# A change to a kernel

A Trainium2 kernel in Tile. Each change is traced through the code before it is run; then its result is given, and at the end why.

## The inputs

From the reference program:

~~~python
kernel_name = 'mk_flamingo_gated_d2_seqx_r4_b9f3e1'
~~~

The reference program's inputs, by name, type and shape:

~~~text
x: float32 [32, 112, 256]
ctx_512: float32 [32, 375, 128]
g_xattn: float32 [2]
g_ffn: float32 [2]
L0_xattn_Wq: float32 [256, 256]
L0_xattn_bq: float32 [256]
L0_xattn_Wk: float32 [128, 256]
L0_xattn_bk: float32 [256]
L0_xattn_Wv: float32 [128, 256]
L0_xattn_bv: float32 [256]
L0_xattn_Wo: float32 [256, 256]
L0_xattn_bo: float32 [256]
L0_ffn_wf: float32 [256, 256]
L0_ffn_uf: float32 [256, 256]
L0_ffn_bf: float32 [256]
L0_ffn_wi: float32 [256, 256]
L0_ffn_ui: float32 [256, 256]
L0_ffn_bi: float32 [256]
L0_ffn_wc: float32 [256, 256]
L0_ffn_uc: float32 [256, 256]
L0_ffn_bc: float32 [256]
L0_ffn_wo: float32 [256, 256]
L0_ffn_uo: float32 [256, 256]
L0_ffn_bo: float32 [256]
L0_ffn_in_c: float32 [256]
L1_xattn_Wq: float32 [256, 1024]
L1_xattn_Wk: float32 [128, 1024]
L1_xattn_Wv: float32 [128, 1024]
L1_xattn_Wo: float32 [1024, 256]
L1_xattn_bo: float32 [256]
L1_ffn_centroids: float32 [64, 256]
L1_ffn_expert_biases: float32 [64]
L1_ffn_Ws_up: float32 [256, 128]
L1_ffn_Ws_down: float32 [128, 256]
L1_ffn_W_up: float32 [64, 256, 128]
L1_ffn_W_down: float32 [64, 128, 256]
~~~

## The kernel

This version passes the check below. Parts that the changes do not touch are left out, as marked.

~~~python
from collections import deque
from contextlib import ExitStack
import concourse.bass as bass
import concourse.tile as tile
from concourse import mybir
from concourse._compat import with_exitstack
from concourse.masks import make_identity
F32 = mybir.dt.float32
F32R = mybir.dt.float32r
BF = mybir.dt.bfloat16
I32 = mybir.dt.int32
AF = mybir.ActivationFunctionType
ALU = mybir.AluOpType
AX = mybir.AxisListType
ET = mybir.EngineType
PSUM = bass.MemoryType.PSUM
DRAM = bass.MemoryType.DRAM
B, S, D = 32, 112, 256
# ... lines 19 to 21 left out
G = 4
NG = B // G
GT = G * S
INNER = 1024
E, F, TOPK = 64, 128, 8
# ... lines 27 to 30 left out
NT = (B * S * TOPK - E) // 128 + E
# ... lines 32 to 34 left out
NROW = 836
@with_exitstack
def flamingo_kernel(ctx: ExitStack, tc: tile.TileContext, a: dict, out: bass.AP):
    nc = tc.nc
    const = ctx.enter_context(tc.tile_pool(name="const", bufs=1))
    small = ctx.enter_context(tc.tile_pool(name="small", bufs=4))
    dram = ctx.enter_context(tc.tile_pool(name="dram", bufs=1, space=DRAM))
    ident = const.tile([128, 128], F32, tag="ident", name="ident")
    make_identity(nc, ident)
    cols = const.tile([128, 14], F32, tag="cols", name="cols")
    nc.sync.dma_start(cols, a["cols"])
    rows = const.tile([S, NROW], F32, tag="rows", name="rows")
    nc.scalar.dma_start(rows, a["rows"].partition_broadcast(S))
    tg = const.tile([S, 4], F32, tag="tg", name="tg")
    nc.scalar.activation(tg, rows[:, R_G : R_G + 4], AF.Tanh)
    xd = dram.tile([B, S, D], F32, tag="xd", name="xd")
    x2d = dram.tile([B, S, D], F32, tag="x2d", name="x2d")
    def inverse_std(var, n, tag):
        v = small.tile([S, n], F32, tag="rs_v", name=f"rs_v_{tag}")
# ... lines 54 to 75 stand in the diff
        if scale is None:
            nc.scalar.copy(hi, src)
            nc.vector.tensor_tensor(lo, src, hi.bitcast(F32), ALU.subtract)
        else:
            nc.scalar.activation(hi, src, AF.Copy, scale=scale)
            nc.vector.scalar_tensor_tensor(lo, src, scale, hi.bitcast(F32), ALU.mult, ALU.subtract)
    class Fill:
        def __init__(self, *names):
            self.queues = {n: deque() for n in names}
            self.order = deque(names)
        def add(self, name, pieces):
            self.queues[name].append(pieces)
        def one(self, name):
            q = self.queues[name]
            while q:
                try:
                    next(q[0])
                    return True
                except StopIteration:
                    q.popleft()
            return False
        def step(self, n=1, name=None):
            for _ in range(n):
                if name:
                    self.one(name)
                    continue
                for _ in range(len(self.order)):
                    self.order.rotate(-1)
                    if self.one(self.order[-1]):
                        break
        def drain(self, name=None):
            names = [name] if name else self.order
            while any(self.queues[m] for m in names):
                for m in names:
                    self.one(m)
# ... lines 111 to 115 left out
    line = const.tile([128, 128], F32, tag="line", name="line")
# ... lines 117 to 119 left out
    before = const.tile([S, S], BF, tag="before", name="before")
# ... lines 121 to 130 left out
    ybuf = dram.tile([B * S * TOPK, D], F32, tag="ybuf", name="ybuf")
    xTd = dram.tile([NG, 128, 2, GT], F32, tag="xTd", name="xTd")
# ... lines 133 to 143 left out
    def route(g, x4, pool, psum):
        mv, rstd = yield from row_stats(x4, f"e{g}")
        row = pool.tile([S, G, XR], F32, tag="row", name=f"row_{g}", bufs=2)
        for j in range(G):
            nc.vector.tensor_scalar(
                row[:, j, :D], x4[:, j, :], mv[:, j, 0:1], rstd[:, j : j + 1],
                ALU.subtract, ALU.mult,
# ... lines 151 to 170 left out
        rest = pool.tile([S, G, E], F32, tag="rest", name=f"rest_{g}")
# ... lines 172 to 175 left out
        nc.vector.tensor_tensor(
            biased, aff, rows[:, R_EB : R_EB + E].unsqueeze(1).to_broadcast([S, G, E]), ALU.add
        )
        for j in range(G):
            top = small.tile([S, TOPK], F32, tag="top", name=f"top_{g}_{j}")
            nc.vector.max(top, biased[:, j, :])
            nc.vector.match_replace(rest[:, j, :], top, biased[:, j, :], REPLACED)
            yield
        nc.vector.tensor_tensor(mask, rest, biased, ALU.not_equal)
# ... lines 185 to 187 left out
        def line_tile(name, dtype=F32, shape=(1, E), bufs=1):
            return small.tile(list(shape), dtype, tag=name, name=f"{name}_{g}", bufs=bufs)
# ... lines 190 to 196 left out
        nc.vector.tensor_scalar(up, routing["count"], 127.0, None, ALU.add)
# ... lines 198 to 205 left out
        nc.vector.tensor_tensor(new, routing["col"], col, ALU.subtract)
# ... lines 207 to 211 left out
        nc.vector.scalar_tensor_tensor(past, ti, end, past, ALU.is_ge, ALU.add)
# ... lines 213 to 216 left out
        nc.vector.tensor_scalar(m3[:, 0], blocks, 128.0, None, ALU.mult)
        nc.vector.tensor_copy(m3[:, 1], off)
        nc.vector.tensor_tensor(m3[:, 2], pc[:1, 3, :], routing["blocks"], ALU.subtract)
        nc.vector.scalar_tensor_tensor(m3[:, 2], m3[:, 2], 128.0, off, ALU.mult, ALU.subtract)
        has = line_tile("has")
        nc.vector.tensor_tensor(has, routing["blocks"], blocks, ALU.is_gt)
        nc.vector.tensor_tensor(has, has, m3[:, 2], ALU.mult)
        routing["off"] = line_tile("off", bufs=2)
        nc.vector.tensor_tensor(routing["off"], has, off, ALU.add)
# ... lines 226 to 230 left out
        nc.tensor.matmul(pr, before, mask, start=False, stop=False, **kw)
# ... lines 232 to 242 left out
        slot = pool.tile([S, G, E], F32, tag="rest", name=f"slot_{g}")
        by = [p3[:, i, :].unsqueeze(1).to_broadcast([S, G, E]) for i in range(3)]
        nc.vector.tensor_tensor(slot, rank, by[0], ALU.is_ge)
        nc.vector.tensor_tensor(slot, slot, by[2], ALU.mult)
        nc.vector.tensor_tensor(rank, rank, by[1], ALU.add)
        yield
        nc.vector.tensor_tensor(slot, slot, rank, ALU.add)
        nc.vector.scalar_tensor_tensor(slot, slot, 1.0, mask, ALU.add, ALU.mult)
# ... lines 251 to 255 left out
        for j in range(G):
            for k in range(TOPK):
                junk = small.tile([S, E], F32, tag="junk", name=f"junk_{g}_{j}_{k}", bufs=2)
                nc.vector.scalar_tensor_tensor(
                    junk, slot[:, j, :], row[:, j, C_POS + k : C_POS + k + 1], aff[:, j, :],
                    ALU.is_equal, ALU.mult, accum_out=w[:, j, k : k + 1],
# ... lines 262 to 265 left out
        nc.vector.tensor_scalar(w, w, 1.0, None, ALU.add)
        nc.vector.reciprocal(w, w)
        tot = small.tile([S, G], F32, tag="wtot", name=f"wtot_{g}")
        nc.vector.tensor_reduce(tot, w, AX.X, ALU.add)
        yield
        nc.vector.tensor_scalar(tot, tot, 1e-8, None, ALU.add)
        nc.vector.reciprocal(tot, tot)
        nc.vector.tensor_tensor(
            row[:, :, C_W : C_W + TOPK], w, tot.unsqueeze(2).to_broadcast([S, G, TOPK]), ALU.mult
        )
        pos = pool.tile([S, G, TOPK], I32, tag="pos", name=f"pos_{g}", bufs=2)
        nc.vector.tensor_scalar(pos, row[:, :, C_POS : C_POS + TOPK], -1.0, None, ALU.add)
        tc.keep_in_program_order(
            nc.vector.tensor_scalar(row[:, :, C_TOK], tok0, float(g * GT * TOPK), None, ALU.add)
        )
        yield
        for j in range(G):
            for k in range(TOPK):
                scatter(
                    "x", xbuf, bass.IndirectOffsetOnAxis(ap=pos[:, j, k : k + 1], axis=0),
                    row[:, j, :], None,
                )
            yield
    qkd = [dram.tile([4, 128, 2, G, DC], F32, tag=f"qkd{i}", name=f"qkd{i}") for i in range(2)]
    wvod = [dram.tile([128, NH, D], F32, tag=f"wvod{i}", name=f"wvod{i}") for i in range(2)]
    xTd0 = dram.tile([B, 128, 2, S], F32, tag="xTd0", name="xTd0")
    kd = [dram.tile([6, 2, 128, LKP], BF, tag=f"kd{i}", name=f"kd{i}") for i in range(2)]
# ... lines 293 to 298 stand in the diff
            pool = ph.enter_context(tc.tile_pool(name="a0", bufs=2))
            ps_s = ph.enter_context(tc.tile_pool(name="ps_s0", bufs=2, space=PSUM))
# ... lines 301 to 306 stand in the diff
            def load_x(g):
                x4s[g] = pool.tile([S, G, D], F32, tag="x4", name=f"x4_{g}", bufs=3)
                nc.sync.dma_start(x4s[g], a["x"][g * G : (g + 1) * G].rearrange("b s d -> s b d"))
            cTs = {}
            def load_context(b):
                raw = pool.tile([DC, LKP], F32, tag="raw", name=f"raw0_{b}", bufs=2)
                nc.sync.dma_start(raw, a["ctxT"][:, b, :])
                cT = [pool.tile([DC, LKP], F32R, tag=f"cT{i}", name=f"c0T{i}_{b}") for i in range(2)]
                nc.gpsimd.tensor_copy(cT[0], raw)
                nc.gpsimd.tensor_tensor(cT[1], raw, cT[0].bitcast(F32), ALU.subtract)
                cTs[b] = cT
            load_context(0)
            load_x(0)
            def weights(name, n, width, split_up, queue=nc.sync, pool=wp):
                raw = pool.tile([128, n, width], F32, tag=name, name=f"{name}_raw")
                queue.dma_start(raw, a[name].rearrange("(c p) m -> p c m", p=128))
                if not split_up:
                    return raw
                parts = [wp.tile([128, n, width], F32R, tag=f"{name}{i}", name=f"{name}_{i}") for i in range(2)]
                split(parts[0], parts[1], raw)
                return parts
            wk = weights("wk0", 1, D, True)
            wq = weights("wq0", 2, D, False)
# ... lines 330 to 338 stand in the diff
            qcols = wp.tile([128, 2], F32, tag="qcols", name="qcols")
            nc.vector.tensor_scalar(qcols, cols[:, C_BQ : C_BQ + 2], 0.25, None, ALU.mult)
            identb = wp.tile([S, S], BF, tag="identb", name="identb")
            nc.vector.tensor_copy(identb, ident[:S, :S])
            gbo = wp.tile([S, D], F32, tag="gbo0", name="gbo0")
            pb = psum([S, D], "pb")
            for c in range(2):
                bv = pool.tile([128, S], F32, tag="bv", name=f"bv{c}")
                nc.vector.tensor_scalar(
                    bv, ones[:, :S], cols[:, C_BV + c : C_BV + c + 1], None, ALU.mult
                )
                nc.tensor.matmul(pb, bv, wo[:, c, :], start=(c == 0), stop=(c == 1))
            nc.vector.tensor_tensor(gbo, pb, rows[:, R_BO0 : R_BO0 + D], ALU.add)
            nc.vector.tensor_scalar(gbo, gbo, tg[:, 0:1], None, ALU.mult)
            pad = wp.tile([128, XR], F32, tag="pad", name="pad")
            nc.vector.memset(pad, 0.0)
            nc.vector.memset(pad[:, C_TOK : C_TOK + 1], NONE)
            def clear(b):
                i0, i1 = b * NT // B, (b + 1) * NT // B
                tc.keep_in_program_order(
                    nc.sync.dma_start(
                        xbuf[i0 * 128 : i1 * 128].rearrange("(n p) r -> p n r", p=128),
                        pad.unsqueeze(1).to_broadcast([128, i1 - i0, XR]),
# ... lines 362 to 367 stand in the diff
                t = wp.tile([RP + 3, 8, LKP], BF, tag=f"kstack{i}", name=f"kstack{i}")
                nc.gpsimd.memset(t[RP:], 1.0)
                kbufs.append(t)
            kstacks, qstacks, vs = {}, {}, {}
            def three(hi_mid_lo, src, bias, name):
                p = hi_mid_lo
                n = src.shape[-1]
                rest = pool.tile([128, n], F32, tag=f"rest{n}", name=f"rest_{name}", bufs=1)
                nc.scalar.activation(p[0], src, AF.Identity, bias=bias)
                nc.vector.scalar_tensor_tensor(rest, src, bias, p[0], ALU.add, ALU.subtract)
                nc.vector.tensor_copy(p[1], rest)
                nc.vector.tensor_tensor(p[2], rest, p[1], ALU.subtract)
            def stack_keys(b, half):
                t = kbufs[(2 * b + half) % NK]
                nc.sync.dma_start(
                    t[:RP].rearrange("p h n -> p (h n)"),
                    kd[b % 2][:, half].rearrange("s (d h) n -> s d (h n)", h=8),
# ... lines 385 to 395 left out
            def keys_values(b):
                cT = cTs.pop(b)
# ... lines 398 to 409 left out
                    yield
                for s0, n in ((0, 3), (3, 2), (5, 1)):
                    nc.sync.dma_start(
                        kd[b % 2][s0 : s0 + n].rearrange("s c p n -> p (s c) n"),
                        kp[:, :n].rearrange("p s c n -> p (s c) n"),
                    )
                v_ = pool.tile([128, NKC, D], F32, tag="v", name=f"v_{b}", bufs=3)
                for k0, k1 in ((0, 2), (2, 3)):
                    pv = psum([128, k1 - k0, D], f"pv_{b}_{k0}")
                    n = CH[k0]
                    for kc in range(k0, k1):
                        for i, (u, v) in enumerate(((0, 0), (0, 1), (1, 0))):
                            nc.tensor.matmul(
                                pv[:n, kc - k0], cT[u][:, kc * 128 : kc * 128 + n], wv[v][:, 0, :],
                                start=(i == 0), stop=(i == 2),
                            )
# ... lines 426 to 442 stand in the diff
                    for j in range(G):
                        nc.tensor.transpose(
                            pt[:, j * S : (j + 1) * S], xn[:, j, c * 128 : (c + 1) * 128],
                            ident[:S, :S],
                        )
                    nc.scalar.copy(xT[:, c, :], pt)
                    yield
                qp = pool.tile([128, 2, 3, GT], BF, tag="qp", name=f"qp_{g}", bufs=1)
                for c in range(2):
                    pq = psum([128, GT], f"pq0_{g}_{c}")
                    for kc in range(2):
                        nc.tensor.matmul(
                            pq, wq[:, kc, c * 128 : (c + 1) * 128], xT[:, kc, :],
# ... lines 456 to 469 stand in the diff
                    state[:, m, :], ones[:, :S], cols[:, C_INC + m : C_INC + m + 1], 2.0,
# ... lines 471 to 493 stand in the diff
                        nc.tensor.transpose(
                            pt[:, j, c, :], xn[:, j, c * 128 : (c + 1) * 128], ident[:S, :S]
                        )
                nc.vector.tensor_copy(xT, pt)
                for j in range(2):
                    nc.sync.dma_start(xTd0[t0 + j], xT[:, j])
                yield
                def advance(gates, c, new):
                    nc.vector.scalar_tensor_tensor(
                        gates[:, 0, :], gates[:, 1, :], 1.0, gates[:, 0, :], ALU.add, ALU.mult
                    )
                    nc.vector.scalar_tensor_tensor(
                        gates[:, 2, :], gates[:, 2, :], 1.0, c, ALU.add, ALU.mult
                    )
                    nc.vector.scalar_tensor_tensor(
                        new, gates[:, 2, :], 0.5, gates[:, 0, :], ALU.mult, ALU.add
                    )
                pending = None
                for j in range(2):
                    t = t0 + j
                    c = rec["c"]
                    new = rp.tile([128, 2, S], F32, tag="c", name=f"c_{t}", bufs=2)
                    for m in range(2):
                        pg = ps_g.tile([128, 3, S], F32, tag="g", name=f"pg_{t}_{m}")
                        for q in range(3):
                            cs = slice(q * D + m * 128, q * D + m * 128 + 128)
                            for k in range(2):
                                nc.tensor.matmul(
                                    pg[:, q, :], wg[:, k, cs], xT[:, j, k, :],
# ... lines 523 to 527 left out
                        for q in range(3):
                            cs = slice(q * D + m * 128, q * D + m * 128 + 128)
                            for k in range(2):
                                nc.tensor.matmul(
                                    pg[:, q, :], ug[:, k, cs], c[:, k, :],
                                    start=False, stop=(q == 2 and k == 1), skip_group_check=True,
                                )
                        if m:
                            rec["c"] = new
                        gates = rp.tile([128, 3, S], F32, tag="gates", name=f"gates_{t}_{m}", bufs=2)
# ... lines 538 to 586 left out
                            nc.sync.dma_start(
                                wvod[i][:, 4 * hg + odd : 4 * hg + 4 : 2], f[i].bitcast(F32)
                            )
            nmaxs, pus, pTs, accs = {}, {}, {}, {}
            def scores(b, h):
                half = h // 8
                if h % 8 == 0:
                    nmaxs[b, half] = small.tile([S, 8], F32, tag="nmax", name=f"nmax0_{b}_{half}")
                ps = ps_s.tile([S, LKP], F32, tag="s", name=f"ps0_{b}_{h}")
                nc.tensor.matmul(
                    ps, qstacks[b, half][:RP, h % 8], kstacks[b, half][:RP, h % 8],
                    start=True, stop=True,
                )
                nc.vector.tensor_reduce(
                    nmaxs[b, half][:, h % 8 : h % 8 + 1], ps[:, :LKV], AX.X, ALU.max, negate=True
                )
            def maxima(b, half):
# ... lines 604 to 614 stand in the diff
                nc.scalar.copy(mT, pm)
                for s in range(3):
                    nc.sync.dma_start(
                        qstacks[b, half][RP + s : RP + s + 1],
                        mT[8 * s : 8 * s + 8],
                    )
            def exponentials(b, hq, kc):
                half = hq // 2
                n = CH[kc]
                n1 = min(LKP - kc * 128, 128)
                pt = ps_t.tile([128, GT], F32, tag="t", name=f"pt0_{b}_{hq}_{kc}")
                for j in range(4):
                    h = hq % 2 * 4 + j
                    nc.tensor.matmul(
                        pt[:n1, j * S : (j + 1) * S],
                        kstacks[b, half][:, h, kc * 128 : kc * 128 + n1],
                        qstacks[b, half][:, h], start=True, stop=True,
# ... lines 632 to 635 left out
                if kc == 1:
                    accs[b, hq] = pool.tile([128, GT], F32, tag="acc", name=f"acc_{b}_{hq}", bufs=5)
                    nc.gpsimd.tensor_tensor(accs[b, hq], pTs[b, hq, 0], pT, ALU.add)
                elif kc == 2:
                    nc.gpsimd.tensor_tensor(accs[b, hq][:n], accs[b, hq][:n], pT[:n], ALU.add)
            def attend(b, half, kc):
# ... lines 642 to 652 left out
                for q in range(2):
                    pTs.pop((b, 2 * half + q, kc))
            def finish(b):
                u = pool.tile([128, 4, S], F32, tag="usb", name=f"usb_{b}", bufs=1)
                nc.scalar.copy(u, pus.pop(b).rearrange("p a r s -> p (a r) s"))
                pz = psum([128, GT], f"pz_{b}")
                for q in range(4):
                    nc.tensor.matmul(
                        pz[32 * q : 32 * q + 32], ones[:, :32], accs.pop((b, q)),
# ... lines 662 to 670 left out
                inv = small.tile([S, NH], F32, tag="inv", name=f"inv0_{b}")
# ... lines 672 to 682 left out
                for r in range(2):
                    nc.vector.tensor_tensor(
                        o[:, :, :, r], puT[:, :, r, :, r],
                        invs[:, :, :, r].unsqueeze(3).to_broadcast([S, 2, 4, 16]), ALU.mult,
                    )
                yield
                yield
                poT = psum([128, 2, S], f"poT_{b}")
                of = o.rearrange("s a i r d -> s a (i r d)")
                for c in range(2):
                    nc.tensor.transpose(poT[:, c], of[:, c], ident[:S, :S])
                oT = pool.tile([128, 2, S], F32, tag="oT", name=f"oT_{b}", bufs=1)
                nc.scalar.copy(oT, poT)
                yield
                po = psum([S, D], f"po0_{b}")
                for c in range(2):
                    nc.tensor.matmul(po, oT[:, c], wo[:, c, :], start=(c == 0), stop=(c == 1))
                xb = x4s[b // G][:, b % G, :]
# ... lines 701 to 711 stand in the diff
                stack_queries(0, half)
            load_context(2)
            run(keys_values(1))
            for half in range(2):
                stack_keys(1, half)
                stack_queries(1, half)
            load_x(1)
            for h in range(16):
# ... lines 720 to 725 stand in the diff
            for b in range(B):
                clear(b)
                if b + 3 < B:
                    load_context(b + 3)
                if b + 2 < B:
# ... lines 731 to 746 stand in the diff
                    if s % 2 and s > 1:
                        attend(b, half if s % 6 > 1 else 0, kc - 1 if s % 6 > 1 else 2)
                    if s == 1 and b:
                        attend(b - 1, 1, 2)
                        later.append(finish(b - 1))
                    if s % 6 == 5 and b + 1 < B:
                        later.append(maxima(b + 1, half))
# ... lines 754 to 759 stand in the diff
                        if b % G == 2:
                            fill.drain("queries")
                        for i in range(2):
                            stack_keys(b + 2, i)
                            stack_queries(b + 2, i)
            attend(B - 1, 1, 2)
            for it in later:
# ... lines 767 to 772 stand in the diff
                next(last)
            def rest():
                fill.drain()
                run(last)
            return rest, rec
    def recurrence_output(g, pool, psum, w, x4):
        wot, cterm = w
        xT = pool.tile([128, G, 2, S], F32, tag="xn", name=f"xTo_{g}", bufs=1)
        nc.sync.dma_start(xT, xTd0[g * G : (g + 1) * G].rearrange("b p c s -> p b c s"))
        for j in range(G):
            po = psum([S, D], f"ph_{g}_{j}")
            for k in range(2):
                nc.tensor.matmul(po, xT[:, j, k, :], wot[:, k, :], start=(k == 0), stop=(k == 1))
            h = pool.tile([S, D], F32, tag="h0", name=f"h0_{g}_{j}", bufs=1)
            nc.vector.tensor_tensor(h, po, cterm, ALU.add)
            nc.scalar.activation(h, h, AF.Tanh)
            nc.vector.scalar_tensor_tensor(
                x4[:, j, :], h, tg[:, 2:3], x4[:, j, :], ALU.mult, ALU.add
            )
            yield
    def attention1(rest, rec, rec_pools):
        with ExitStack() as ph:
            wp = ph.enter_context(tc.tile_pool(name="wvo", bufs=1))
            wvo = [wp.tile([128, NH, D], F32R, tag=f"wvo{i}", name=f"wvo{i}") for i in range(2)]
            gbo = wp.tile([S, D], F32, tag="gbo", name="gbo")
            nc.vector.tensor_scalar(gbo, rows[:, R_BO1 : R_BO1 + D], tg[:, 1:2], None, ALU.mult)
            wot = wp.tile([128, 2, D], F32, tag="wot", name="wot")
            cterm = wp.tile([S, D], F32, tag="cterm", name="cterm")
            cpool = ph.enter_context(tc.tile_pool(name="c1", bufs=2))
            xgs, xTs, cts, qks, qs = {}, {}, {}, {}, {}
            def context(b):
                raw = cpool.tile([DC, LKP], F32, tag="rawT", name=f"rawT_{b}", bufs=1)
                nc.sync.dma_start(raw, a["ctxT"][:, b, :])
                rawn = cpool.tile([KC, NKC, DC], F32, tag="rawN", name=f"rawN_{b}", bufs=1)
# ... lines 807 to 809 left out
                for t, r in ((cT, raw), (cN, rawn)):
                    nc.gpsimd.tensor_copy(t[0], r)
                    nc.gpsimd.tensor_tensor(t[1], r, t[0].bitcast(F32), ALU.subtract)
                cts[b] = (cT, cN)
            def load_x(g):
                xgs[g] = cpool.tile([S, G, D], F32, tag="xg", name=f"xg_{g}")
# ... lines 816 to 822 left out
            uot = cpool.tile([128, 2, D], F32, tag="qk0", name="uot")
            nc.sync.dma_start(uot, a["uot"].rearrange("(c p) m -> p c m", p=128))
            nc.vector.tensor_scalar(uot, uot, 0.5, None, ALU.mult)
# ... lines 826 to 832 left out
            rest()
            cfin = wp.tile([128, 2, S], F32, tag="cfin", name="cfin")
            nc.vector.tensor_copy(cfin, rec["c"])
            rec_pools.close()
            pool = ph.enter_context(tc.tile_pool(name="a1", bufs=2))
            rpool = ph.enter_context(tc.tile_pool(name="route", bufs=1))
            ps_s = ph.enter_context(tc.tile_pool(name="ps_s", bufs=3, space=PSUM))
            ps_t = ph.enter_context(tc.tile_pool(name="ps_t", bufs=2, space=PSUM))
            ps_m = ph.enter_context(tc.tile_pool(name="ps_m", bufs=1, space=PSUM))
            ps_o = ph.enter_context(tc.tile_pool(name="ps_o", bufs=1, space=PSUM))
            def psum_t(shape, name):
                return ps_t.tile(shape, F32, tag="t", name=name)
            fill = deque()
            def step(n=1):
                for _ in range(n):
                    while fill:
                        try:
                            next(fill[0])
                            break
                        except StopIteration:
                            fill.popleft()
            def prepare(g):
                x4 = xgs[g]
                yield from recurrence_output(g, pool, psum_t, (wot, cterm), x4)
                mv, rstd = yield from row_stats(x4, f"a{g}")
                xn = pool.tile([S, G, D], F32, tag="xn", name=f"xn_{g}", bufs=1)
                for j in range(G):
                    nc.vector.tensor_scalar(
                        xn[:, j, :], x4[:, j, :], mv[:, j, 0:1], rstd[:, j : j + 1],
                        ALU.subtract, ALU.mult,
                    )
                    yield
                nc.gpsimd.tensor_tensor(
                    x4, x4, gbo.unsqueeze(1).to_broadcast([S, G, D]), ALU.add
                )
                xT = [pool.tile([128, 2, GT], F32R, tag=f"xT{i}", name=f"xT{i}_{g}") for i in range(2)]
                for c in range(2):
                    pt = psum_t([128, GT], f"ptn_{g}_{c}")
                    for j in range(G):
                        nc.tensor.transpose(
                            pt[:, j * S : (j + 1) * S], xn[:, j, c * 128 : (c + 1) * 128],
# ... lines 874 to 878 left out
            def queries(k, j):
                w, xT = qks[k], xTs[k // 4]
                pq = ps_m.tile([128, GT], F32, tag="m", name=f"pq_{k}_{j}")
                n = 0
                for u, v in ((0, 0), (0, 1), (1, 0)):
                    for c in range(2):
                        nc.tensor.matmul(
                            pq, w[u][:, c, j, :], xT[v][:, c, :], start=(n == 0), stop=(n == 5)
                        )
                        n += 1
                q = [pool.tile([128, GT], F32R, tag=f"q{i}", name=f"q{i}_{k}_{j}", bufs=7) for i in range(2)]
                split(q[0], q[1], pq)
                qs[k, j] = q
            po = {}
            class Item:
                def __init__(self, n):
# ... lines 895 to 898 left out
                    self.nmax = small.tile([S, 4], F32, tag="nmax", name=f"nmax_{n}")
                    self.tot = small.tile([S, 4], F32, tag="tot", name=f"tot_{n}")
                    self.inv = small.tile([S, 4], F32, tag="inv", name=f"inv_{n}")
                    self.pT = {}
                def scores(self, j):
# ... lines 904 to 908 left out
                    nc.vector.tensor_reduce(
                        self.nmax[:, j : j + 1], ps[:, :LKV], AX.X, ALU.max, negate=True
                    )
                    nc.scalar.activation(
                        self.p[:, j, :LKV], ps[:, :LKV], AF.Exp,
                        bias=self.nmax[:, j : j + 1], accum_out=self.tot[:, j : j + 1],
                    )
                def normalise(self, j0):
                    js = slice(j0, j0 + 2)
                    nc.vector.reciprocal(self.inv[:, js], self.tot[:, js])
                    nc.vector.tensor_scalar(
                        self.p[:, j0, :LKV], self.p[:, j0, :LKV], self.inv[:, j0 : j0 + 1],
                        None, ALU.mult,
# ... lines 922 to 949 left out
                def output(self):
# ... lines 951 to 963 left out
                    if self.hg == 3:
                        xb = xgs[self.g][:, self.b4, :]
                        nc.vector.scalar_tensor_tensor(xb, o, tg[:, 1:2], xb, ALU.mult, ALU.add)
                        if self.b4 == 3:
# ... lines 968 to 971 left out
                            fill.append(route(self.g, xgs[self.g], rpool, psum_t))
# ... lines 973 to 975 left out
            nc.vector.tensor_tensor(cterm, pc, rows[:, R_BOF : R_BOF + D], ALU.add)
            for _ in prepare(0):
                pass
            for j in range(4):
                queries(0, j)
# ... lines 981 to 985 left out
            N = 16 * NG
            for n in range(N):
                it, prev = items[n], items.pop(n - 1, None)
                nx = items[n + 1] = Item(n + 1) if n + 1 < N else None
                g, hg, b4, k = it.g, it.hg, it.b4, it.k
                if b4 == 0 and k + 1 < 4 * NG:
                    load_qk(k + 1)
                if hg == 1 and b4 == 0 and g + 1 < NG:
                    load_x(g + 1)
                if hg == 2 and b4 == 0 and g + 1 < NG:
                    fill.appendleft(prepare(g + 1))
                if n % 16 >= 12 and it.b + 5 < B:
# ... lines 998 to 1003 left out
                step(2)
                it.transpose(0)
                it.transpose(1)
                if k + 1 < 4 * NG and b4 < 3:
                    queries(k + 1, b4)
                    if b4 == 2:
                        queries(k + 1, 3)
# ... lines 1011 to 1014 left out
                step(1)
# ... lines 1016 to 1019 left out
                step(1)
# ... lines 1021 to 1024 left out
            while fill:
                step()
    def experts():
        with ExitStack() as ph:
            wp = ph.enter_context(tc.tile_pool(name="we", bufs=1))
            resident = ExitStack()
            w = resident.enter_context(tc.tile_pool(name="wres", bufs=1)).tile(
# ... lines 1032 to 1036 left out
            sh = wp.tile([S, B, D], F32, tag="sh", name="sh")
# ... lines 1038 to 1045 left out
            nc.vector.tensor_scalar(slot1, slot1, 1.0, None, ALU.add)
            wcol = wp.tile([1, NT], I32, tag="wcol", name="wcol")
            ps_t = ph.enter_context(tc.tile_pool(name="ps_te", bufs=2, space=PSUM))
            ps_u = ph.enter_context(tc.tile_pool(name="ps_u", bufs=3, space=PSUM))
            ps_y = ph.enter_context(tc.tile_pool(name="ps_y", bufs=3, space=PSUM))
# ... lines 1051 to 1062 left out
            with tc.tile_pool(name="sh", bufs=2) as pool:
                for g in range(NG):
# ... lines 1065 to 1070 left out
            def column(i, engine):
                return nc.values_load(
                    wcol[:1, i : i + 1], engines=(engine,), min_val=0, max_val=(E - 1) * 512,
# ... lines 1074 to 1084 left out
            def transpose(i, pool):
                t = tiles[i]
                t["wu"] = pool.tile([128, 2, F], F32, tag="wu", name=f"wu_{i}")
                nc.scalar.copy(
                    t["wu"].rearrange("p c f -> p (c f)"),
                    wflat[:, bass.ds(column(i, ET.Activation), 2 * F)],
# ... lines 1091 to 1096 left out
            def up(i, pool):
# ... lines 1098 to 1108 left out
                for m, src in enumerate((xr[:, C_W : C_W + TOPK], k8)):
                    nc.vector.scalar_tensor_tensor(
                        junk[:, m], xr[:, C_POS : C_POS + TOPK], slot1[:, i : i + 1], src,
                        ALU.is_equal, ALU.mult, accum_out=t["wd"][:, m : m + 1],
                    )
                t["to"] = pool.tile([128, 1], I32, tag="to", name=f"to_{i}", bufs=8)
                nc.vector.tensor_scalar(
                    t["to"], t["wd"][:, 1:2], xr[:, C_TOK : C_TOK + 1], None, ALU.add
                )
            def down(i, pool):
                t = tiles.pop(i)
                py = ps_y.tile([128, D], F32, tag="y", name=f"py_{i}")
                nc.tensor.matmul(
                    py, t["h"], wflat[:, bass.ds(column(i, ET.PE) + 2 * F, D)], start=True, stop=True
# ... lines 1123 to 1126 left out
                else:
                    nc.vector.tensor_scalar(y, py, t["wd"][:, 0:1], None, ALU.mult)
                scatter(
                    "y", ybuf, bass.IndirectOffsetOnAxis(ap=t["to"], axis=0), y, None,
                    bounds_check=B * S * TOPK - 1, oob_is_err=False,
                )
            with tc.tile_pool(name="e", bufs=3) as pool:
# ... lines 1134 to 1147 left out
            with tc.tile_pool(name="ec", bufs=4) as pool:
                for b in range(B):
                    if b % G == 0:
                        g = b // G
                        x4 = pool.tile([S, G, D], F32, tag="x4", name=f"x4c_{g}", bufs=2)
                        nc.sync.dma_start(
                            x4, x2d[g * G : (g + 1) * G].rearrange("b s d -> s b d")
                        )
                    yb = pool.tile([S, TOPK, D], F32, tag="yb", name=f"yb_{b}")
                    (nc.sync if b % 2 else nc.scalar).dma_start(
                        yb,
                        ybuf[b * S * TOPK : (b + 1) * S * TOPK].rearrange("(s k) d -> s k d", k=TOPK),
                    )
                    yr = pool.tile([S, D], F32, tag="yr", name=f"yr_{b}", bufs=2)
                    nc.vector.tensor_reduce(yr, yb.rearrange("s k d -> s d k"), AX.X, ALU.add)
                    nc.vector.tensor_tensor(yr, yr, sh[:, b, :], ALU.add)
                    xb = x4[:, b % G, :]
                    nc.vector.scalar_tensor_tensor(xb, yr, tg[:, 3:4], xb, ALU.mult, ALU.add)
                    if b % G == G - 1:
                        nc.gpsimd.dma_start(
                            out[g * G : (g + 1) * G].rearrange("b s d -> s b d"), x4
                        )
# ... lines 1170 to 1177 stand in the diff
    import numpy as np
    import concourse.bacc as bacc
    from concourse.bass_utils import run_bass_kernel_spmd as run
    i = {k: np.asarray(v) for k, v in inputs.items()}
    def col(*names):
        return [i[n].reshape(2, 128).T for n in names]
    turned = np.arange(D).reshape(2, 8, 16).transpose(0, 2, 1).reshape(D)
    ctxT = np.zeros((DC, B, LKP), np.float32)
    ctxT[:, :, :LKV] = i["ctx_512"].transpose(2, 0, 1)
    arrays = {
        "x": i["x"],
        "ctxT": ctxT,
        "ctx": i["ctx_512"],
        "cols": np.concatenate(
            [i[n][turned].reshape(2, 128).T for n in ("L0_xattn_bq", "L0_xattn_bk")]
            + col("L0_xattn_bv", "L0_ffn_in_c",
                "L0_ffn_bc", "L0_ffn_bi", "L0_ffn_bf"), 1),
        "rows": np.concatenate(
# ... lines 1196 to 1200 left out
        "wo0": i["L0_xattn_Wo"],
        "wg": np.concatenate([i["L0_ffn_wc"].T, i["L0_ffn_wi"].T, i["L0_ffn_wf"].T], 1),
        "ug": np.concatenate([i["L0_ffn_uc"].T, i["L0_ffn_ui"].T, i["L0_ffn_uf"].T], 1),
# ... lines 1204 to 1222 left out
    out = nc.dram_tensor("out", (B, S, D), F32, kind="ExternalOutput").ap()
    with tile.TileContext(nc) as tc:
        flamingo_kernel(tc, aps, out)
    return run(nc, [arrays], core_ids=[0]).results[0]["out"]
~~~

## The check

Each version is built for the chip and then run in the instruction-level simulator with its race detector on. The run must end, and the outputs must be finite and agree with the reference within bounds. A version can fail by a data race, a semaphore race, a deadlock, NaN or inf, wrong values, a read of memory that it has not written, or a refusal by the build. The simulator fills memory that was never written with NaN and refuses most reads of bytes that still belong to an earlier tile. Tile gives a tile its slot at its first write; tiles of one tag take their slots in the order in which the code first writes them, while other ready work may be reordered; a deadlock over slots is found when the kernel is built.

## Change 1, to the kernel above

~~~diff
--- before.py
+++ after.py
@@ -54,22 +54,33 @@
         y = small.tile([S, n], F32, tag="rs_y", name=f"rs_y_{tag}")
         t = small.tile([S, n], F32, tag="rs_t", name=f"rs_t_{tag}")
         nc.vector.tensor_scalar(v, var, EPS, None, ALU.add)
+        yield
         nc.vector.tensor_scalar(t.bitcast(I32), v.bitcast(I32), 1, None, ALU.logical_shift_right)
+        yield
         nc.vector.tensor_scalar(y.bitcast(I32), t.bitcast(I32), -1, MAGIC, ALU.mult, ALU.add)
+        yield
         for _ in range(3):
             nc.vector.tensor_tensor(t, y, y, ALU.mult)
+            yield
             nc.vector.scalar_tensor_tensor(t, t, -0.5, v, ALU.mult, ALU.mult)
+            yield
             nc.vector.scalar_tensor_tensor(y, t, 1.5, y, ALU.add, ALU.mult)
+            yield
         return y
-    def row_stats(x4, tag, at_once=1):
+    def at_once(steps):
+        while True:
+            try:
+                next(steps)
+            except StopIteration as e:
+                return e.value
+    def row_stats(x4, tag):
         mv = small.tile([S, G, 2], F32, tag="mv", name=f"mv_{tag}")
         for j in range(G):
             st = small.tile([S, 6], F32, tag="bn", name=f"bn_{tag}_{j}")
             nc.vector.bn_stats(st, x4[:, j, :])
             nc.vector.bn_aggr(mv[:, j, :], st)
-            if (j + 1) % at_once == 0:
-                yield
-        rstd = inverse_std(mv[:, :, 1], G, tag)
+            yield
+        rstd = at_once(inverse_std(mv[:, :, 1], G, tag))
         yield
         return mv, rstd
     def split(hi, lo, src, scale=None):
@@ -293,6 +304,8 @@
     qd = [dram.tile([2, 6, 128, GT], BF, tag=f"qd{i}", name=f"qd{i}") for i in range(2)]
     RP = 96
     CH = (128, 128, LKV - 256)
+    MANUAL = {ET.PE}
+    PM = 4
     def layer0(rp, ps_g):
         with ExitStack() as ph:
             wp = ph.enter_context(tc.tile_pool(name="w0", bufs=1))
@@ -301,6 +314,8 @@
             ps_t = ph.enter_context(tc.tile_pool(name="ps_t0", bufs=2, space=PSUM))
             ps_m = ph.enter_context(tc.tile_pool(name="ps_m0", bufs=2, space=PSUM))
             ps_u = ph.enter_context(tc.tile_pool(name="ps_u0", bufs=1, space=PSUM))
+            order = ph.enter_context(ExitStack())
+            order.enter_context(tc.manual_schedule(engines=MANUAL))
             def psum(shape, name, dtype=F32):
                 return ps_m.tile(shape, dtype, tag="m", name=name)
             x4s = {}
@@ -330,9 +345,9 @@
             nc.vector.tensor_scalar(wq, wq, 0.25, None, ALU.mult)
             wv = weights("wv0", 1, D, True)
             load_context(1)
-            wo = weights("wo0", 2, D, False, nc.scalar)
-            wg = weights("wg", 2, 3 * D, False, nc.scalar, rp)
-            ug = weights("ug", 2, 3 * D, False, nc.scalar, rp)
+            wo = weights("wo0", 2, D, False)
+            wg = weights("wg", 2, 3 * D, False, nc.sync, rp)
+            ug = weights("ug", 2, 3 * D, False, nc.sync, rp)
             nc.vector.tensor_scalar(ug, ug, 0.5, None, ALU.mult)
             hcols = rp.tile([128, 14], F32, tag="hcols", name="hcols")
             nc.vector.tensor_scalar(hcols, cols, 0.5, None, ALU.mult)
@@ -362,6 +377,28 @@
                     )
                 )
             fill = Fill("keys", "recurrence", "queries", "fold")
+            between = Fill("maxima", "rows", "steps")
+            def betweens(n):
+                for _ in range(n):
+                    for name in between.order:
+                        between.one(name)
+            def normed(x, n, tag, xn):
+                mv = small.tile([S, n, 2], F32, tag=f"mv{n}", name=f"mv_{tag}")
+                st = small.tile([S, n, 6], F32, tag=f"bn{n}", name=f"bn_{tag}")
+                for j in range(n):
+                    nc.vector.bn_stats(st[:, j], x(j))
+                    if j:
+                        nc.vector.bn_aggr(mv[:, j - 1, :], st[:, j - 1])
+                    yield
+                nc.vector.bn_aggr(mv[:, n - 1, :], st[:, n - 1])
+                yield
+                rstd = yield from inverse_std(mv[:, :, 1], n, tag)
+                for j in range(n):
+                    nc.vector.tensor_scalar(
+                        xn[:, j, :], x(j), mv[:, j, 0:1], rstd[:, j : j + 1],
+                        ALU.subtract, ALU.mult,
+                    )
+                    yield
             NK = 6
             kbufs = []
             for i in range(NK):
@@ -426,17 +463,16 @@
                     nc.scalar.copy(v_[:n, k0:k1], pv[:n])
                     yield
                 vs[b] = v_
+            xns = {}
+            def query_rows(g):
+                xn = pool.tile([S, G, D], F32, tag="xn", name=f"xn0_{g}", bufs=1)
+                x4 = x4s[g]
+                yield from normed(lambda j: x4[:, j, :], G, f"q{g}", xn)
+                xns[g] = xn
             def queries(g):
                 x4 = x4s[g]
-                mv, rstd = yield from row_stats(x4, f"q{g}", 4)
-                xn = pool.tile([S, G, D], F32, tag="xn", name=f"xn0_{g}", bufs=1)
-                for j in range(G):
-                    nc.vector.tensor_scalar(
-                        xn[:, j, :], x4[:, j, :], mv[:, j, 0:1], rstd[:, j : j + 1],
-                        ALU.subtract, ALU.mult,
-                    )
+                xn = xns.pop(g)
                 nc.gpsimd.tensor_tensor(x4, x4, gbo.unsqueeze(1).to_broadcast([S, G, D]), ALU.add)
-                yield
                 xT = pool.tile([128, 2, GT], F32, tag="xT", name=f"x0T_{g}", bufs=1)
                 for c in range(2):
                     pt = psum([128, GT], f"ptq_{g}_{c}")
@@ -456,14 +492,12 @@
                             start=(kc == 0), stop=(kc == 1),
                         )
                     three([qp[:, c, i] for i in range(3)], pq, qcols[:, c : c + 1], f"q{g}_{c}")
-                    yield
-                for s0, n, i in ((0, 3, 0), (3, 2, 1), (5, 1, 2)):
-                    for c in range(2):
+                    for s0, n, i in ((0, 3, 0), (3, 2, 1), (5, 1, 2)):
                         nc.sync.dma_start(
                             qd[g % 2][c, s0 : s0 + n].rearrange("s p n -> p s n"),
                             qp[:, c, i].unsqueeze(1).to_broadcast([128, n, GT]),
                         )
-                yield
+                    yield
             state = wp.tile([128, 2, S], F32, tag="c0", name="c0")
             for m in range(2):
                 nc.vector.tensor_scalar(
@@ -471,23 +505,17 @@
                     ALU.mult, ALU.mult,
                 )
             rec = {"c": state}
+            rns = {}
+            def step_rows(t0):
+                xn = pool.tile([S, 2, D], F32, tag="xnr", name=f"xnr_{t0}", bufs=2)
+                x4 = x4s[t0 // G]
+                yield from normed(lambda j: x4[:, (t0 + j) % G, :], 2, f"r{t0}", xn)
+                rns[t0] = xn
             def recur(t0):
-                mv = small.tile([S, 2, 2], F32, tag="mvr", name=f"mvr_{t0}")
-                for j in range(2):
-                    st = small.tile([S, 6], F32, tag="bn", name=f"bnr_{t0}_{j}")
-                    nc.vector.bn_stats(st, x4s[t0 // G][:, (t0 + j) % G, :])
-                    nc.vector.bn_aggr(mv[:, j, :], st)
-                yield
-                rstd = inverse_std(mv[:, :, 1], 2, f"r{t0}")
-                yield
-                xn = pool.tile([S, 2, D], F32, tag="xnr", name=f"xnr_{t0}", bufs=1)
+                while t0 not in rns:
+                    yield
+                xn = rns.pop(t0)
                 xT = rp.tile([128, 2, 2, S], F32, tag="xTr", name=f"xTr_{t0}", bufs=2)
-                for j in range(2):
-                    nc.vector.tensor_scalar(
-                        xn[:, j, :], x4s[t0 // G][:, (t0 + j) % G, :], mv[:, j, 0:1],
-                        rstd[:, j : j + 1], ALU.subtract, ALU.mult,
-                    )
-                yield
                 pt = psum([128, 2, 2, S], f"ptr_{t0}")
                 for j in range(2):
                     for c in range(2):
@@ -604,11 +632,19 @@
                 nmax = nmaxs.pop((b, half))
                 n3 = small.tile([S, 3, 8], BF, tag="n3", name=f"n3_{b}_{half}")
                 rest = small.tile([S, 8], F32, tag="nrest", name=f"nrest_{b}_{half}")
-                nc.vector.tensor_copy(n3[:, 0], nmax)
-                nc.vector.tensor_tensor(rest, nmax, n3[:, 0], ALU.subtract)
-                nc.vector.tensor_copy(n3[:, 1], rest)
-                nc.vector.tensor_tensor(n3[:, 2], rest, n3[:, 1], ALU.subtract)
-                yield
+                def parts():
+                    nc.vector.tensor_copy(n3[:, 0], nmax)
+                    yield
+                    nc.vector.tensor_tensor(rest, nmax, n3[:, 0], ALU.subtract)
+                    yield
+                    nc.vector.tensor_copy(n3[:, 1], rest)
+                    yield
+                    nc.vector.tensor_tensor(n3[:, 2], rest, n3[:, 1], ALU.subtract)
+                    yield
+                between.add("maxima", parts())
+                for _ in range(PM):
+                    yield
+                between.drain("maxima")
                 pm = psum([24, S], f"pm_{b}_{half}", BF)
                 nc.tensor.transpose(pm, n3.rearrange("p s h -> p (s h)"), identb)
                 mT = pool.tile([24, S], BF, tag="mT", name=f"mT_{b}_{half}")
@@ -701,11 +737,13 @@
                 nc.vector.scalar_tensor_tensor(xb, po, tg[:, 0:1], xb, ALU.mult, ALU.add)
                 nc.sync.dma_start(xd[b], xb)
                 if b % 2 and b < B - 1:
+                    between.add("steps", step_rows(b - 1))
                     fill.add("recurrence", recur(b - 1))
             def run(it):
                 for _ in it:
                     pass
             run(keys_values(0))
+            run(query_rows(0))
             run(queries(0))
             for half in range(2):
                 stack_keys(0, half)
@@ -720,6 +758,7 @@
                 scores(0, h)
                 if h % 8 == 7:
                     run(maxima(0, h // 8))
+            run(query_rows(1))
             later = deque()
             fill.add("fold", fold())
             PLAN = ("keys",) * 4 + ("queries",) * 2
@@ -731,16 +770,19 @@
                     fill.add("keys", keys_values(b + 2))
                 if b % G == 2 and b // G + 2 < NG:
                     load_x(b // G + 2)
-                if b % G == 2 and b // G + 2 < NG or b == 0:
-                    fill.add("queries", queries(b // G + 2 if b else 1))
+                if b % G == 3 and b // G + 2 < NG:
+                    between.add("rows", query_rows(b // G + 2))
+                if b % G == 0 and b // G + 1 < NG:
+                    fill.add("queries", queries(b // G + 1))
                 h = 0
                 for s in range(12):
                     half, kc, q = s // 6, s % 6 // 2, s % 2
                     exponentials(b, 2 * half + q, kc)
-                    if b + 1 < B:
-                        for _ in range((2, 1, 1)[s % 3]):
+                    for _ in range((2, 1, 1)[s % 3]):
+                        if b + 1 < B:
                             scores(b + 1, h)
                             h += 1
+                        betweens(1)
                     for it in list(later):
                         if next(it, True):
                             later.remove(it)
@@ -754,6 +796,8 @@
                     queue = ("recurrence", PLAN[s // 2])[s % 2]
                     if queue == "queries" and not fill.queues[queue]:
                         queue = "fold"
+                    elif queue == "queries" and s == 9 and b % G == 0:
+                        between.drain("rows")
                     fill.step(1, queue)
                     if s == 7 and b + 2 < B:
                         fill.drain("keys")
@@ -767,6 +811,8 @@
                 run(it)
             run(finish(B - 1))
             fill.drain("fold")
+            between.drain()
+            run(step_rows(B - 2))
             last = recur(B - 2)
             for _ in range(4):
                 fill.step(1, "recurrence")
@@ -1170,8 +1216,7 @@
     rec_pools = ExitStack()
     rp = rec_pools.enter_context(tc.tile_pool(name="rec", bufs=1, side="right"))
     ps_g = rec_pools.enter_context(tc.tile_pool(name="ps_g", bufs=1, space=PSUM, side="right"))
-    with tc.manual_schedule(engines={ET.PE}):
-        rest, rec = layer0(rp, ps_g)
+    rest, rec = layer0(rp, ps_g)
     attention1(rest, rec, rec_pools)
     experts()
 def kernel(**inputs):
~~~

### Trace

1. The hunks, in order.
 - `inverse_std` becomes a stepped generator. `at_once` drives it, and `row_stats` yields per j.
 - `MANUAL` and `PM = 4` are added, and the PE manual schedule moves inside `layer0`.
 - Loads of `wo0`, `wg` and `ug` move from the scalar queue to sync.
 - `between = Fill("maxima", "rows", "steps")`, `betweens` and `normed` are new (tags `mv4`, `bn4`, `mv2`, `bn2`).
 - `queries` loses its statistics to `query_rows` (tag `xn`, bufs 1), and the `qd` DMAs move into the c loop.
 - `recur` loses its statistics to `step_rows` (tag `xnr`, bufs 2) and gains `while t0 not in rns: yield`.
 - `maxima` defers its four vector operations to `between`.
 - `finish` adds `step_rows` next to `recur`. The main loop adds `betweens(1)`, new times for rows and queries, and a drain at s=9.
 - The tail drains `between` and runs `step_rows(B - 2)`. The outer `with` is removed.

2. Manual schedule. `order` is entered last into `ph`, so it closes first, still after every layer-0 instruction. `rest()` ran outside the schedule before and does so now. The extent is unchanged in effect.

3. Does `inverse_std` lose its return value? `at_once` returns `e.value`, and `normed` uses `yield from`, so `y` arrives both ways. Tags `rs_v`, `rs_y` and `rs_t` have four slots. The "rows" and "steps" queues keep at most two sets alive in layer 0, each queue running one generator at a time. This closes.

4. Weight loads. Each raw tile is written by its DMA before its first scaling or matmul, and only the issuing engine changes. The Trainium skill's DMA page says SP and ACT queues run on the same 16 engines, with order coming from semaphores, which Tile generates.

5. Is `xns[g]` ready when `queries(g)` pops it? For g=0, `run(query_rows(0))` comes first. For g=1, `run(query_rows(1))` precedes the loop. For g=2, rows are added at b=3 and `queries(2)` at b=4. `normed` with n=4 has 4+1+12+4 = 21 yields, so 22 calls. Sixteen `betweens` fall in b=3, and the drain at b=4, s=9 precedes the first queries step there. Statistics read raw `x4` before the `gbo` add in `queries`. This closes for g=7 as well (b=27, 28).

6. Is `maxima` late? Half 0 is appended at s=5 and gets four yields at s=6..9, with the transpose at s=10, before `exponentials` of the next b. Half 1 is appended at s=11, yields at s=0..3 and transposes at s=4. The first `exponentials` of half 1 is at s=6. `between.drain("maxima")` forces the `n3` writes first. The order holds.

7. `step_rows` against `x4` slots (bufs 3). Group g's slot is reloaded for g+3 at b=4g+6. `step_rows(4g+2)` is added in b=4g+4 and needs 2+1+12+2 = 17 yields, 18 calls, while one b gives 16. It ends in b=4g+5, before the reload.

8. The tail of the recurrence. Before, `recur` yielded after the statistics, after `inverse_std`, after the normalisation and after the `xTd0` DMA: four yields. The tail is `for _ in range(4): fill.step(1, "recurrence")` and `next(last)`. Four calls therefore left `last` at the yield before `pending = None`. It read `c = rec["c"]` only in `rest()`, after `fill.drain()` had finished the queued `recur(28)`.
 Now `rns` holds 30, so the first `next(last)` covers the whole prologue. The second enters the loop with j=0, t=30 and executes `c = rec["c"]`.

9. Has `recur(28)` finished by then? It is added by the last piece of `finish(29)`, which is appended at b=30, s=1 and advanced once per s from s=2. Three yields are printed, so the last piece is at s=5 or later, and lines 662-682 may hold more. Take s=5: `betweens` for s=6..11 gives 2+1+1+2+1+1 = 8 calls, and 10 more are needed in b=31, reached at s=6. Any recurrence step before that which reaches `recur(28)` only spins in the `while`. Real steps are then s=6, 8, 10 and the first two of the tail: the prologue and four loop pieces. With two hidden yields in `finish`, the row is ready only at s=9, which leaves s=10 and two tail steps: the prologue and two loop pieces. A full `recur` covers four (t, m) trips. The loop's yields lie in omitted lines (523-527, 538 on). At least three must exist, or `next(last)` would end early. The old prologue of four plus a two-b budget of 12 steps suggests about eight.

10. Follow eight yields with the later start. At the second `next(last)`, `recur(28)` is inside t=28, so `rec["c"]` is still `c_27`. Then `last` computes t=30 from `c_27`. The only guard is generator order: `rec["c"]` is a Python name, and Tile's tracking cannot put a newer tile there.

11. What does that do to tag `c`, bufs=2? Take `c_27` in slot A and `c_28` in slot B. `c_29` needs a slot at its first write. `c_28` is read by the very `advance` that writes `c_29`, so B may still be held. A is held by `c_27`, which `last` still reads in its t=30 `advance`; that instruction writes `c_30`. First writes within a tag follow code order. If `c_29` is written first in the code, `c_30` waits behind `c_29`, `c_29` waits for `c_27`, and `c_27` waits for the write of `c_30`. That is a cycle.

12. Other alignments. If `c_30` is written before `c_29`, it takes A once `c_27`'s readers end. `c_29` then needs `c_30` released, which needs t=31's `advance` writing `c_31`, queued behind `c_29`: a cycle again. If `last` picks up `c_28` and first writes `c_30` after `c_29`, the unread `c_29` frees its slot, and the run ends with t=30 computed from the wrong state. Only if `recur(28)` reaches t=29, m=1 in its few pieces is the state right.

13. Weighing. Rows, maxima, queries and slot lifetimes close. The tail does not: three of the four `next(last)` calls now run inside the recurrence, ahead of the queued `recur(28)`, which itself starts late because of the 18-call `step_rows`. The likeliest alignment closes a slot cycle on tag `c`, which the build would find before any values exist. The next likeliest is wrong values. The omitted yields leave some doubt between the two.

Verdict before the run: it deadlocks (chance of passing: 7 in 100).

### Result

The version deadlocked.

~~~text
DeadlockException: Deadlock detected!
Tile pg_28_1_11598 (needed by I-11599, InstMatmult from kernel.py::549) is waiting for a slot of tag 'g' of pool 'ps_g' (bufs=1); all of that tag's slots are held by pg_30_0_11591.
Tile qk0_1_12015 (needed by I-12017, InstDMACopy from kernel.py::866) is waiting for a slot of tag 'qk0' of pool 'c1' (bufs=2); all of that tag's slots are held by qk0_0_11675, uot_11671.
Tile qk1_2_12402 (needed by I-12404, InstDMACopy from kernel.py::866) is waiting for a slot of tag 'qk1' of pool 'c1' (bufs=2); all of that tag's slots are held by qk1_0_11676, qk1_1_12016.
Tile xg_2_14200 (needed by I-14201, InstDMACopy from kernel.py::862) is waiting for a slot of tag 'xg' of pool 'c1' (bufs=2); all of that tag's slots are held by xg_0_11669, xg_1_12405.
Tile rawT_7_13500 (needed by I-13501, InstDMACopy from kernel.py::851) is waiting for a slot of tag 'rawT' of pool 'c1' (bufs=1); all of that tag's slots are held by rawT_6_13389.
Tile rawN_7_13502 (needed by I-13503, InstDMACopy from kernel.py::853) is waiting for a slot of tag 'rawN' of pool 'c1' (bufs=1); all of that tag's slots are held by rawN_6_13391.
Tile cT0_6_13393 (needed by I-13397, InstTensorCopy from kernel.py::857) is waiting for a slot of tag 'cT0' of pool 'c1' (bufs=6); all of that tag's slots are held by cT0_0_11661, cT0_1_11683, cT0_2_11695, cT0_3_11707, cT0_4_11721, cT0_5_13283.
Tile cN0_6_13395 (needed by I-13399, InstTensorCopy from kernel.py::857) is waiting for a slot of tag 'cN0' of pool 'c1' (bufs=6); all of that tag's slots are held by cN0_0_11663, cN0_1_11685, cN0_2_11697, cN0_3_11709, cN0_4_11723, cN0_5_13285.
If the tiles on a line above must be live at the same time, raise bufs= for their tag or give some of them another tag.
  line 1269, in kernel: with tile.TileContext(nc) as tc:
~~~

## Trying a fix

Step 8 found the fault: the repeated `next(last)`. It surfaces on tag `g` of `ps_g` (bufs=1), where `pg_30_0` holds the slot that `pg_28_1` needs. The repair can stop `last` after its prologue; keeping all four `fill.step` calls leaves `recur(28)` its pieces.

~~~diff
--- before.py
+++ after.py
@@ -817,5 +817,5 @@
             for _ in range(4):
                 fill.step(1, "recurrence")
-                next(last)
+            next(last)
             def rest():
                 fill.drain()
~~~

One `next(last)` emits the transposes, `xTr_30` and the `xTd0` stores, then stops before `rec["c"]` is read. In `rest()`, `fill.drain()` finishes `recur(28)` before `last` allocates `pg_30_0`, so tag `g` keeps the order of t. The prologue still uses layer 0's pools while they are open. The remaining risk is a fault elsewhere in the change that the deadlock hid, such as a race or a wrong value; the printed queues give no sign of one. Chance of passing: 88 in 100.

The patched version passed the check.

The pass confirms that stopping `last` after its prologue removes the deadlock, and that nothing hidden behind it fails this check; the patched version was not run on a chip. The patch cures the fault: `fill.drain()` in `rest()` finishes the queued recurrence before `last` reads `rec["c"]`. It gives up the wrong interleaving of the two gate loops, and it also moves the prologue of `last` from after the first `fill.step` call to after the fourth.

## Why change 1 failed

The rule comes from the message and the code: a PSUM slot is free only after the last use of its tile, and under `tc.manual_schedule(engines=MANUAL)` PE keeps program order. A second tile's matmul placed before the first tile's remaining matmuls therefore waits for ever when `bufs=1`. The yield between a tile's matmuls with `wg` and those with `ug` lies in left-out lines, but the message's numbers bear it out: only six numbers lie between `pg_30_0_11591` and `pg_28_1_11598`, as many as the matmuls with `wg`, so the matmuls of `pg_30_0` with `ug` come later. Before the change, the four yields ahead of `pending = None` kept all four `next(last)` calls inside the prologue.

On a chip. The build stops while the instructions are being ordered, so no program exists and nothing reaches a chip.

The trace in hindsight. The verdict before the run was right, but by the wrong slot. Step 8 decided it: the second `next(last)` enters the loop ahead of the queued `recur(28)`.

Step 13's "likeliest alignment closes a slot cycle on tag `c`" is false: the cycle is on tag `g`, which the steps never tested. Step 11's "that instruction writes `c_30`" is false too: in the printed `advance`, the instruction that reads `c` writes `gates[:, 2, :]`, and a later one that does not read `c` writes `new`. The printed readers of `c_27` therefore do not themselves wait for the write of `c_30`, and steps 11 and 12 name no other link that would close their cycles on tag `c`. Step 12's "the run ends with t=30 computed from the wrong state" leaves out that PSUM slot too; that outcome was not run. Step 5's "(b=27, 28)" for g=7 is false: rows are added at b=23 and queries at b=24.

Step 9's "about eight" yields was a guess over left-out lines. The result settles that `recur(28)` had not begun m=1 of t=28 when the second `next(last)` ran. Step 10's stale `c_27` follows for the failing version; the patched version does not have it.

To carry over. When yields are moved out of a generator, recount every caller that advances it a fixed number of times. Then check whether two instances can interleave on a `bufs=1` tag whose matmuls stand in a manually ordered PE stream, and whether one can read a Python name such as `rec["c"]` before the other has set it.
